# A change to a kernel

A Trainium2 kernel in raw Bass. Each change is traced through the code before it is run; then its result is given, and at the end why.

## The inputs

From the reference program:

~~~python
kernel_name = 'mk_seq_postln_d2_jaxref_r4_e9c903'
~~~

The reference program's inputs, by name, type and shape:

~~~text
L0_attn_x: float32 [8, 512, 256]
L0_attn_Wqkv: float32 [256, 768]
L0_attn_Wproj: float32 [256, 256]
L0_attn_bproj: float32 [256]
L0_attn_alpha: float32 [16]
L0_attn_beta: float32 [16]
L0_attn_gamma: float32 [16]
L0_attn_A: float32 [4, 32, 32]
L0_attn_Wphi1: float32 [4, 32, 16]
L0_attn_bphi1: float32 [4, 16]
L0_attn_Wphi2: float32 [4, 16, 4]
L0_attn_bphi2: float32 [4, 4]
L0_attn_Wpsi1: float32 [4, 32, 32]
L0_attn_bpsi1: float32 [4, 32]
L0_attn_ln_g: float32 [4, 32]
L0_attn_ln_b: float32 [4, 32]
L0_attn_Wpsi2: float32 [4, 32, 4]
L0_attn_bpsi2: float32 [4, 4]
L0_attn_mixing: float32 [4]
L0_attn_temp_scale: float32 []
L0_ffn_slot_query: float32 [1, 16, 256]
L0_ffn_d_Wq: float32 [256, 256]
L0_ffn_d_Wk: float32 [256, 256]
L0_ffn_d_Wv: float32 [256, 256]
L0_ffn_d_Wo: float32 [256, 256]
L0_ffn_d_bq: float32 [256]
L0_ffn_d_bk: float32 [256]
L0_ffn_d_bv: float32 [256]
L0_ffn_d_bo: float32 [256]
L0_ffn_c_Wq: float32 [256, 256]
L0_ffn_c_Wk: float32 [256, 256]
L0_ffn_c_Wv: float32 [256, 256]
L0_ffn_c_Wo: float32 [256, 256]
L0_ffn_c_bq: float32 [256]
L0_ffn_c_bk: float32 [256]
L0_ffn_c_bv: float32 [256]
L0_ffn_c_bo: float32 [256]
L0_ffn_e_ln_g: float32 [16, 256]
L0_ffn_e_ln_b: float32 [16, 256]
L0_ffn_e_W1: float32 [16, 256, 1024]
L0_ffn_e_b1: float32 [16, 1024]
L0_ffn_e_Wg: float32 [16, 256, 1024]
L0_ffn_e_bg: float32 [16, 1024]
L0_ffn_e_W2: float32 [16, 1024, 256]
L0_ffn_e_b2: float32 [16, 256]
L1_attn_Wq: float32 [256, 256]
L1_attn_Wk: float32 [256, 256]
L1_attn_Wv: float32 [256, 256]
L1_attn_Wo: float32 [256, 256]
L1_attn_gn_weight: float32 [256]
L1_attn_gn_bias: float32 [256]
L1_ffn_wqkv: float32 [2, 256, 1536]
L1_ffn_q_scale: float32 [2, 64]
L1_ffn_k_scale: float32 [2, 64]
L1_ffn_wo: float32 [2, 512, 256]
L1_ffn_ln_g: float32 [2, 256]
L1_ffn_ln_b: float32 [2, 256]
L1_ffn_w1: float32 [2, 256, 1364]
L1_ffn_b1: float32 [2, 1364]
L1_ffn_w2: float32 [2, 682, 256]
L1_ffn_b2: float32 [2, 256]
~~~

## The kernel

This version passes the check below. Parts that the changes do not touch are left out, as marked.

~~~python
import concourse.bass as bass
from concourse import mybir
from contextlib import ExitStack
F32 = mybir.dt.float32
BF16 = mybir.dt.bfloat16
ACT = mybir.ActivationFunctionType
ALU = mybir.AluOpType
AX = mybir.AxisListType
P = 128
SEQS, TOKENS, CH = 8, 512, 256
TILES = TOKENS // P
CHUNKS = CH // P
EPS = 1e-5
def split(ap, *sizes):
    names = "abcd"[:len(sizes)]
    return ap.rearrange(f"p ({' '.join(names)}) -> p {' '.join(names)}", **dict(zip(names, sizes)))
# ... lines 17 to 24 left out
        self.e, self.s, self.continues, self.seen = e, s, continues, {}
    def wait_ge(self, sem, value):
        if isinstance(sem, str):
            value += self.continues.get(sem, ("", 0))[1] if value else 0
            sem = self.s[sem]
        if value > self.seen.get(id(sem), 0):
            self.seen[id(sem)] = value
            self.e.wait_ge(sem, value)
class Chain:
    def __init__(self, sem):
        self.sem, self.n = sem, 0
    def up(self):
        self.n += 1
        return self.sem
class Ring:
    def __init__(self, banks, uses, counts):
        self.banks, self.place, self.uses, self.counts = banks, {u: n for n, u in enumerate(uses)}, uses, counts
# ... lines 42 to 47 left out
        kind, unit, index = self.uses[n]
# ... lines 49 to 52 left out
        self.arena, self.at, self.end = arena, at, end
    def take(self, n):
        at = self.at
# ... lines 56 to 58 left out
UNITS, UNIT, HALF, HD1, H1 = 32, 4, 8, 16, 16
STACK, ROWS = 96, 8
LAG = 2
def tasks1():
    at = {(u, t): [] for u in range(-LAG, UNITS) for t in range(TILES)}
    gates = iter(range(9))
    for u in range(-1, 5):
        for t in (1, 3):
            for k in gates:
                at[u, t].append(("gate", 0, k))
                break
    for k in range(SEQS):
        if k + 1 < SEQS:
            for h in (0, 1):
                for side in (0, 1):
                    at[4 * k + 2 * h, side].append(("qk", 2 * k + 2 + h, side))
            for t, step in enumerate(((4 * k + 1, 0), (4 * k + 1, 2), (4 * k + 1, 3), (4 * k + 3, 1))):
# ... lines 76 to 85 stand in the diff
            if k + 1 < SEQS:
                at[4 * k + 4, 0].append(("apply", b, 0))
                at[4 * k + 4, 1].append(("turn0", b, 0))
                at[4 * k + 4, 3].append(("turn1", b, 0))
    for n, step in enumerate(((3, 0), (3, 2), (3, 3))):
        at[step].append(("slot", 0, n))
    return at
GATE_IN, GATE_OUT = (1, 2, 3, 4, 5, 6, 8, 12, 14), (2, 3, 4, 5, 6, 7, 9, 13, 15)
# ... lines 94 to 100 stand in the diff
    def layout1(self):
        nc, r = self.nc, Columns(self.arena, self.R, self.END)
        self.w1qkv = split(r.take(1536), CHUNKS, 3, CH)
        self.whole = [r.take(2 * TOKENS) for _ in range(2)]
        self.parts = [split(r.take(3 * TOKENS // 2).bitcast(BF16), 3, TOKENS) for _ in range(2)]
        self.rows16 = [r.take(TOKENS // 2).bitcast(BF16) for _ in range(2)]
        values = [r.take(TILES * H1 * 32)]
        self.ex = [split(r.take(UNIT * TOKENS), UNIT, TOKENS) for _ in range(3)]
        values.append(r.take(TILES * H1 * 32))
        self.values = [split(v, TILES, H1, 32) for v in values]
        self.stack = [r.take(2 * UNIT * TOKENS // 2) for _ in range(4)]
        self.shift16 = [split(r.take(TILES * ROWS * UNIT // 2).bitcast(BF16), TILES, ROWS, UNIT) for _ in range(4)]
        self.maxima = [r.take(32) for _ in range(2)]
        assert r.at >= self.R + 11296 + 2048 * EARLY2
        self.w1proj = split(r.take(1024), 4, CH)
        setup = r.take(160)
        self.alpha = setup[:, 0:2]
        self.beta16 = split(setup[:, 2:34].bitcast(BF16)[:, 0:48], 3, H1)
        self.brest = split(setup[:, 40:72], 2, H1)
        self.factor = split(r.take(32), 4, SEQS)
        self.sums = [r.take(4 * TOKENS) for _ in range(2)]
# ... lines 122 to 124 left out
        r.at = here
        g = r.take(16 + 9 * P)
        self.wqk = split(r.take(1024), CHUNKS, H1, 2 * HD1)
        self.g_mean = split(g[:, 0:16], CHUNKS, SEQS)
        self.g_flat = g[:, 0:16]
        self.g_area = [g[:, 16 + i * P:16 + (i + 1) * P] for i in range(9)]
        self.meet, self.const = split(r.take(512), CHUNKS, 256), r.take(16)[:, 0:2]
        once = self.sums[1]
        self.slot_w = [split(once[:, at:at + 512], CHUNKS, CH) for at in (0, 512)]
        self.q_blk, self.q_T = split(once[:, 1024:1536], CHUNKS, 16, 16), split(once[:, 1536:1568], CHUNKS, 16)
        self.stacks_dram = nc.dram_tensor("stacks", (2 * SEQS, 2, STACK, HALF * TOKENS), BF16).ap()
        self.shift_dram = nc.dram_tensor("shifts", (UNITS, ROWS * UNIT, TOKENS), BF16).ap()
# ... lines 137 to 152 left out
    def tensor1(self, e, w):
# ... lines 154 to 156 left out
        before = None
        for u, t in self.steps1():
            for j in range(UNIT):
                n = u + LAG
                if n < UNITS:
                    k = (n * TILES + t) * UNIT + j
                    stack = split(self.stack[n % 4].bitcast(BF16), 2, UNIT, TOKENS)
# ... lines 164 to 166 left out
                    e.matmul(self.psum[:, k % 3], stack[0:STACK, 0, j, t * P:(t + 1) * P], stack[0:STACK, 1, j, :],
                             start=True, stop=True).then_inc(s["a_max"], 1)
                if u >= 0:
                    k = (u * TILES + t) * UNIT + j
                    stack = split(self.stack[u % 4].bitcast(BF16), 2, UNIT, TOKENS)
                    w.wait_ge("a_shl%d" % (u % 4), 16 * (u // 4 + 1))
                    if k >= 2:
                        w.wait_ge("a_e", k - 1)
                    e.matmul(self.psum[:, 3 + k % 2], stack[:, 1, j, t * P:(t + 1) * P], stack[:, 0, j, :],
                             start=True, stop=True).then_inc(s["a_exp"], 1)
# ... lines 177 to 184 left out
        for kind, unit, index in TAIL:
# ... lines 186 to 189 left out
    def tensor1_values(self, e, w, u, t):
        s, b, g, k = self.s, u // 4, u % 4, u * TILES + t
        ex, v, bank = self.ex[k % 3], self.values[b % 2], self.psum[:, 5 + u % 2]
        w.wait_ge("a_e", 4 * k + 4)
        w.wait_ge("a_vr", 4 * b + 4)
# ... lines 195 to 198 left out
        i.then_inc(s["a_av"], 1)
    def tensor1_task(self, e, w, kind, unit, index):
        s = self.s
        if kind not in MISC:
# ... lines 203 to 205 left out
        if emptied and emptied[0] == "a_gated":
            w.wait_ge("a_gated", GATE_OUT[emptied[1] - 1])
        elif emptied and emptied[0] == "slot":
            w.wait_ge(("s_blk", "s_met", "s_con")[emptied[1]], 1)
        elif emptied:
            w.wait_ge(*emptied)
        if kind == "qk":
            b, c = divmod(unit, 2)
            w.wait_ge("l_wqkv", 16)
# ... lines 215 to 217 left out
            i.then_inc(s["a_qk"], 1)
        elif kind == "v":
# ... lines 220 to 222 left out
            i.then_inc(s["a_v"], 1)
        elif kind == "shift":
# ... lines 225 to 228 left out
            i.then_inc(s["a_shift"], 1)
        elif kind == "proj":
            sums = self.sums[unit % 2]
            w.wait_ge("a_scale", 4 * unit + 4)
            w.wait_ge("l_wproj", 16)
# ... lines 234 to 236 left out
            i.then_inc(s["a_proj"], 1)
        elif kind == "turn0" or kind == "turn1":
            c = 1 if kind == "turn1" else 0
            w.wait_ge("a_norm", unit + 1)
# ... lines 241 to 245 left out
        elif kind == "slot":
            flat = lambda ap: ap.rearrange("p h s -> p (h s)")
            w.wait_ge("l_slot", 32)
# ... lines 249 to 259 left out
    def tensor1_gate(self, e, w, k, bank):
        s, S = self.s, self.S
        ax, hid, phi, psi, dev, sq, rs, pg, psi2 = self.g_area
        qk = ax
        w.wait_ge("a_gated", GATE_IN[k])
        w.wait_ge("l_small", 16)
        if k == 0:
            w.wait_ge("l_wqk", 16)
# ... lines 268 to 288 left out
        i.then_inc(s["a_gate"], 1)
    def scalar1(self, e, w):
# ... lines 291 to 293 left out
        for u, t in self.steps1():
            if u >= 0:
                ex = self.ex[(u * TILES + t) % 3]
                for j in range(UNIT):
                    k = (u * TILES + t) * UNIT + j
                    w.wait_ge("a_exp", k + 1)
                    if u * TILES + t >= 3:
                        w.wait_ge("a_av", u * TILES + t - 2)
                    e.activation(ex[:, j], self.psum[:, 3 + k % 2], ACT.Exp).then_inc(s["a_e"], 1)
            if t == 1 and 0 <= u + 1 < UNITS:
                n = u + 1
                w.wait_ge("a_shift", n + 1)
                if n >= 2:
                    w.wait_ge("a_sho%d" % (n % 2), 16 * (n // 2))
                e.activation(self.rows16[n % 2][0:ROWS * UNIT], self.psum[0:ROWS * UNIT, 7], ACT.Copy).then_inc(s["a_rows"], 1)
            for task in self.at1[u, t]:
                self.scalar1_task(e, w, *task)
        for kind, unit, index in TAIL:
# ... lines 312 to 315 left out
    def scalar1_task(self, e, w, kind, unit, index):
        s, S, bank = self.s, self.S, self.psum[:, 7]
        if kind == "qk":
            n = 2 * unit + index
            w.wait_ge("a_qk", n + 1)
# ... lines 321 to 325 left out
            if index == 0:
                w.wait_ge("a_setup", 1)
                e.activation(whole, bank, ACT.Copy, scale=self.alpha[:, unit % 2:unit % 2 + 1]).then_inc(s["a_whole"], 1)
            else:
                e.activation(whole, bank, ACT.Copy).then_inc(s["a_whole"], 1)
        elif kind == "v":
            w.wait_ge("a_v", 4 * unit + index + 1)
            w.wait_ge("a_made_p", 2)
            if unit >= 2:
                w.wait_ge("a_av", 16 * (unit - 1))
            e.activation(self.values[unit % 2][:, index, :, 0:HD1], split(bank[:, 0:CH], H1, HD1), ACT.Copy).then_inc(s["a_vr"], 1)
        elif kind == "turn1":
            w.wait_ge("a_put1", unit + 1)
            e.activation(self.xT[:, unit, 1, 1:], bank, ACT.Copy).then_inc(s["a_xTa"], 1)
        elif kind == "slot" and index == 1:
            w.wait_ge("s_mm", 2)
            e.activation(self.meet.rearrange("p a b -> p (a b)"), bank, ACT.Copy).then_inc(s["s_met"], 1)
# ... lines 343 to 348 stand in the diff
                w.wait_ge("a_gate", 2)
                w.wait_ge("l_small", 16)
                e.activation(hid, bank[:, 0:P], ACT.Silu, bias=S("a_bphi1")).then_inc(s["a_gated"], 1)
            elif index == 6:
                w.wait_ge("a_gated", 9)
                e.activation(sq, rs, ACT.Sqrt).then_inc(s["a_gated"], 1)
                w.wait_ge("a_gated", 11)
                e.activation(pg, dev, ACT.Gelu).then_inc(s["a_gated"], 1)
    def vector1(self, e, w):
        s, S = self.s, self.S
        own = self.own1 = Chain(s["a_dve"])
        w.wait_ge("l_keep", 16)
        e.tensor_scalar(self.alpha, S("a_alpha"), HD1 ** -0.5 / 0.72, None, ALU.mult).then_inc(s["a_setup"], 1)
        e.tensor_copy(self.ident16, self.ident).then_inc(own.up(), 1)
# ... lines 363 to 367 left out
        before = None
        for u, t in self.steps1():
            n = u + LAG
            if n < UNITS:
                mx = split(self.maxima[n % 2][:, 0:16], TILES, UNIT)
                for j in range(UNIT):
                    k = (n * TILES + t) * UNIT + j
                    w.wait_ge("a_max", k + 1)
                    e.tensor_reduce(mx[:, t, j:j + 1], self.psum[:, k % 3], AX.X, ALU.max, negate=True).then_inc(s["a_m"], 1)
# ... lines 377 to 381 left out
            if t == TILES - 1 and n < UNITS:
                self.vector1_shift(e, w, n)
        self.vector1_aside(e, w, UNITS - 1)
        for kind, unit, index in TAIL:
# ... lines 386 to 389 left out
    def vector1_setup(self, e, w):
        s, S, own = self.s, self.S, self.own1
        beta, rest = self.beta16, self.brest
        e.tensor_copy(beta[:, 0], S("a_beta")).then_inc(own.up(), 1)
        w.wait_ge(own.sem, own.n)
        e.tensor_tensor(rest[:, 0], S("a_beta"), beta[:, 0], ALU.subtract).then_inc(own.up(), 1)
        w.wait_ge(own.sem, own.n)
        e.tensor_copy(beta[:, 1], rest[:, 0]).then_inc(own.up(), 1)
        w.wait_ge(own.sem, own.n)
# ... lines 399 to 409 stand in the diff
            for n in range(3):
                e.tensor_copy(self.shift16[g][:, :, 2 + n], repeated(beta[:, n, 4 * g:4 * g + 4], TILES)).then_inc(own.up(), 1)
    def vector1_aside(self, e, w, u):
        s, b, g = self.s, u // 4, u % 4
        w.wait_ge("a_av", 4 * u + 4)
        if g == 0 and b >= 2:
            w.wait_ge("a_proj", 4 * (b - 1))
        e.tensor_copy(self.sums[b % 2][:, g * TOKENS:(g + 1) * TOKENS], self.psum[:, 5 + u % 2]).then_inc(s["a_out"], 1)
    def vector1_shift(self, e, w, n):
        s, own, g = self.s, self.own1, n % 4
        mx, rest = (split(self.maxima[n % 2][:, at:at + 16], TILES, UNIT) for at in (0, 16))
        out = self.shift16[g]
        w.wait_ge("a_m", 16 * (n + 1))
        e.tensor_tensor(mx, mx, repeated(self.S("a_beta")[:, 4 * g:4 * g + 4], TILES), ALU.subtract).then_inc(own.up(), 1)
        if n >= 4:
            w.wait_ge("a_shift", n - 3)
        w.wait_ge(own.sem, own.n)
        e.tensor_copy(out[:, :, 0], mx).then_inc(own.up(), 1)
        w.wait_ge(own.sem, own.n)
        e.tensor_tensor(rest, mx, out[:, :, 0], ALU.subtract).then_inc(own.up(), 1)
        w.wait_ge(own.sem, own.n)
        e.tensor_copy(out[:, :, 1], rest).then_inc(s["a_prep"], 1)
    def vector1_task(self, e, w, kind, unit, index):
        s, own, bank = self.s, self.own1, self.psum[:, 7]
        if kind == "qk" and unit < 2:
            self.cut1(e, w, own, s["a_cutv"], unit, index)
        elif kind == "inverse":
            w.wait_ge("a_den_l", 16 * (unit + 1))
            e.reciprocal(self.few, self.few).then_inc(s["a_inv"], 1)
        elif kind == "scale":
            sums = self.sums[unit % 2]
            w.wait_ge("a_inv_l", 64 * (unit + 1))
            w.wait_ge("a_gated", 15)
            for g in (2 * index, 2 * index + 1):
                cols = slice(g * TOKENS, (g + 1) * TOKENS)
                e.scalar_tensor_tensor(sums[:, cols], sums[:, cols], self.factor[:, g, unit:unit + 1], self.dens[:, cols],
                                       ALU.mult, ALU.mult).then_inc(s["a_scale"], 1)
        elif kind == "proj":
            x = self.x_nat[:, unit, index]
            w.wait_ge("a_proj", 4 * unit + index + 1)
            w.wait_ge("a_bias", unit + 1)
            e.tensor_tensor(x, x, bank[:, 0:CH], ALU.add).then_inc(s["a_x"], 1)
        elif kind == "norm":
            self.stats_of(e, w, "a_x", [4 * unit + t + 1 for t in range(TILES)], self.norm1[unit % 2], self.x_nat[:, unit], s["a_stat"])
        elif kind == "apply":
            w.wait_ge("a_rstd", unit + 1)
            self.normalise(e, self.norm1[unit % 2], self.x_nat[:, unit], s["a_norm"])
        elif kind == "turn0":
            w.wait_ge("a_put0", unit + 1)
            e.tensor_copy(self.xT[:, unit, 0, 1:], bank).then_inc(s["a_xTd"], 1)
        elif kind == "gate":
            self.vector1_gate(e, w, index, bank)
        elif kind == "slot" and index == 0:
            head_of = split(self.S("head_of"), CHUNKS, 16)
            w.wait_ge("s_mm", 1)
            for f in range(CHUNKS):
                e.tensor_scalar(self.q_T[:, f], bank[:, f * 16:f * 16 + 16], self.S("d_bq")[:, f:f + 1], 0.25, ALU.add, ALU.mult).then_inc(own.up(), 1)
# ... lines 467 to 470 left out
        elif kind == "slot" and index == 2:
            w.wait_ge("s_mm", 3)
            e.tensor_copy(self.const, bank[:, 0:2]).then_inc(s["s_con"], 1)
    def cut1(self, e, w, own, done, half, side):
        s, n = self.s, 2 * half + side
        whole, left, part = self.whole[n % 2][:, 0:TOKENS], self.whole[n % 2][:, TOKENS:], self.parts[n % 2]
        w.wait_ge("a_whole", n + 1)
        if n >= 2:
            w.wait_ge("a_st%d" % (n % 2), 48 * (n // 2))
        e.tensor_copy(part[:, 0], whole).then_inc(own.up(), 1)
        w.wait_ge(own.sem, own.n)
        e.tensor_tensor(left, whole, part[:, 0], ALU.subtract).then_inc(own.up(), 1)
        w.wait_ge(own.sem, own.n)
        e.tensor_copy(part[:, 1], left).then_inc(own.up(), 1)
        w.wait_ge(own.sem, own.n)
        e.tensor_tensor(part[:, 2], left, part[:, 1], ALU.subtract).then_inc(done, 1)
# ... lines 487 to 500 stand in the diff
            e.tensor_scalar(phi[0:16], bank[0:16, 0:P], S("a_bphi2")[0:16], None, ALU.add).then_inc(gated, 1)
        elif k == 3:
            e.tensor_copy(hid, bank[:, 0:P]).then_inc(gated, 1)
        elif k == 4:
            e.tensor_scalar(psi, bank[:, 0:P], S("a_bpsi1"), None, ALU.add).then_inc(gated, 1)
        elif k == 5:
            e.scalar_tensor_tensor(dev, bank[:, 0:P], -1.0 / 32, psi, ALU.mult, ALU.add).then_inc(gated, 1)
            w.wait_ge(gated, 7)
            e.tensor_tensor(sq, dev, dev, ALU.mult).then_inc(gated, 1)
        elif k == 6:
            e.tensor_scalar(rs, bank[:, 0:P], 1.0 / 32, EPS, ALU.mult, ALU.add).then_inc(gated, 1)
            w.wait_ge(gated, 10)
            e.reciprocal(rs, sq).then_inc(own.up(), 1)
            w.wait_ge(own.sem, own.n)
            e.tensor_tensor(dev, dev, rs, ALU.mult).then_inc(own.up(), 1)
            w.wait_ge(own.sem, own.n)
            e.tensor_scalar(dev, dev, S("a_lng"), S("a_lnb"), ALU.mult, ALU.add).then_inc(gated, 1)
        elif k == 7:
            e.tensor_scalar(psi2[0:16], bank[0:16, 0:P], S("a_bpsi2")[0:16], None, ALU.add).then_inc(gated, 1)
            w.wait_ge(gated, 13)
            e.tensor_tensor(psi2[0:16], psi2[0:16], phi[0:16], ALU.mult).then_inc(own.up(), 1)
            w.wait_ge(own.sem, own.n)
            e.tensor_scalar(psi2[0:16], psi2[0:16], S("a_temp")[0:16], S("a_mix")[0:16], ALU.mult, ALU.mult).then_inc(gated, 1)
        elif k == 8:
            e.scalar_tensor_tensor(self.factor, split(bank[:, 0:32], 4, SEQS), 1.0, spread(S("a_gamma"), [P, 4, SEQS]), ALU.add, ALU.mult).then_inc(gated, 1)
    def gpsimd1(self, e, w):
        s = self.s
        own = self.ownp1 = Chain(s["a_pool"])
        for n in range(2):
# ... lines 530 to 535 stand in the diff
            for task in self.at1[u, t]:
                self.gpsimd1_task(e, w, *task)
        for kind, unit, index in TAIL:
            if kind == "s":
                self.gpsimd2_slot(e, w, unit)
            else:
                self.gpsimd1_task(e, w, kind, unit, index)
    def gpsimd1_task(self, e, w, kind, unit, index):
        s, own = self.s, self.ownp1
        if kind == "qk" and unit >= 2:
            self.cut1(e, w, own, s["a_cutp"], unit, index)
        elif kind == "v" and index == 0:
            w.wait_ge("n%d" % unit, 16)
            w.wait_ge("l_small", 16)
            e.tensor_tensor(self.x_nat[:, unit], self.x_nat[:, unit], repeated(self.S("a_bproj"), TILES), ALU.add).then_inc(s["a_bias"], 1)
        elif kind == "gather":
            rows = self.sums[unit % 2][HD1:P:32]
            w.wait_ge("a_out", 4 * unit + 4)
            w.wait_ge("a_gated", 15)
# ... lines 555 to 560 left out
        elif kind == "inverse":
            w.wait_ge("a_inv", unit + 1)
            e.dma_start(self.dens_dram[unit, 1].rearrange("j t -> (j t)").rearrange("(p n) -> p n", p=P), self.few).then_inc(s["a_inv_s"], 16)
            w.wait_ge("a_inv_s", 16 * (unit + 1))
            for j in range(4):
                e.dma_start(self.dens[32 * j:32 * j + 32], self.dens_dram[unit, 1, j:j + 1].to_broadcast([32, 4 * TOKENS])).then_inc(s["a_inv_l"], 16)
        elif kind == "norm":
            w.wait_ge("a_stat", unit + 1)
# ... lines 569 to 594 stand in the diff
        w.wait_ge("a_st1", 48 * (half + 1))
        if u >= 4:
            w.wait_ge("a_exp", 16 * (u - 3))
        for side in range(2):
            e.dma_start(split(self.stack[u % 4].bitcast(BF16), 2, UNIT * TOKENS)[0:STACK, side],
                        self.stacks_dram[half, side, :, g2 * UNIT * TOKENS:(g2 + 1) * UNIT * TOKENS]).then_inc(s["a_fetch%d" % (u % 4)], 16)
    def sync1_task(self, e, w, kind, unit, index):
        s = self.s
        if kind != "qk":
            return
        n = 2 * unit + index
        if n < 4:
            w.wait_ge("a_cutv", n + 1)
        else:
            w.wait_ge("a_cutp", n - 3)
        part = self.parts[n % 2]
        to = self.stacks_dram[unit, index].rearrange("(n d) (h t) -> n (d h) t", d=HD1, h=HALF)
        if index == 0:
            runs = ((0, part[:, 0:3]), (3, part[:, 0:2]), (5, part[:, 0:1]))
        else:
            runs = ((0, repeated(part[:, 0], 3)), (3, repeated(part[:, 1], 2)), (5, part[:, 2:3]))
        for at, src in runs:
            e.dma_start(to[at:at + src.shape[1]].rearrange("n q t -> q n t"), src).then_inc(s["a_st%d" % index], 16)
# ... lines 618 to 621 left out
TAIL = [("apply", 6, 0), ("gather", 7, 0), ("turn0", 6, 0), ("turn1", 6, 0), ("s", 0, 0), ("s", 1, 0), ("inverse", 7, 0), ("s", 2, 0), ("scale", 7, 0), ("scale", 7, 1),
        ("proj", 7, 0), ("proj", 7, 1), ("s", 3, 0), ("proj", 7, 2), ("proj", 7, 3), ("norm", 7, 0), ("s", 4, 0), ("apply", 7, 0), ("s", 5, 0), ("turn0", 7, 0), ("turn1", 7, 0),
        ("s", 6, 0), ("s", 7, 0), ("s", 8, 0), ("s", 9, 0)]
class Block2:
    SEMS = ["l_slot", "l_dw", "l_cw", "l_eb", "s_mm", "s_blk", "s_met", "s_con", "s_sc", "s_turn", "s_take", "s_add", "s_neg", "s_norm", "s_gath", "s_exp", "s_aT", "s_bias",
            "h_mm", "h_v", "h_p", "h_hT", "h_zero", "q_mm", "q_x", "x_up", "x_act", "x_turn", "x_hidT", "x_down", "x_back", "x_mul", "x_out",
            "k_mm", "k_kv", "c_kb", "c_vb", "c_vo", "c_cp", "c_sc", "c_sub", "c_exp", "c_rden", "c_mul", "c_turn", "c_aT", "c_av", "c_x"]
    SEMS += ["l_e%d" % n for n in range(RING2)]
# ... lines 630 to 664 left out
    def tensor2_slot(self, e, w, n):
        s, ps, a, b, c = self.s, self.psum, n, n - 1, n - 2
        if n == 0:
            w.wait_ge("a_m", 512)
            w.wait_ge("s_met", 1)
            w.wait_ge("s_con", 1)
        for t in range(2):
# ... lines 672 to 679 left out
            if 0 <= b < SEQS:
# ... lines 681 to 683 left out
                else:
                    w.wait_ge("a_e", 512)
# ... lines 686 to 699 left out
        for unit in units:
# ... lines 701 to 834 left out
        unit = 6 + 4 * q + place
# ... lines 836 to 863 left out
        for unit in units:
# ... lines 865 to 919 left out
    def vector2_slot(self, e, w, n):
# ... lines 921 to 940 left out
        if a < SEQS:
            own = self.own1
            for t in range(2):
                w.wait_ge("s_exp", 2 * a + t + 1)
                e.reciprocal(st[:, 8 + t:9 + t], st[:, 4 + t:5 + t]).then_inc(own.up(), 1)
                w.wait_ge(own.sem, own.n)
                e.tensor_scalar(work[:, t], work[:, t], st[:, 8 + t:9 + t], None, ALU.mult).then_inc(s["s_norm"], 1)
    def vector2(self, e, w):
        s, S, ps, own = self.s, self.S, self.psum, self.own1
        o, h, tmp, st = self.o2, self.h2, self.tmp2, self.st2
        w.wait_ge("h_mm", 1)
        e.tensor_tensor(tmp, ps[:, 6, 0:256], S("d_bv"), ALU.add).then_inc(s["h_v"], 1)
        e.tensor_copy(self.chosen[0:EXPERTS], spread(self.ident[0:EXPERTS, 0:EXPERTS], [EXPERTS, EXPERTS, 32])).then_inc(own.up(), 1)
# ... lines 954 to 956 left out
        e.tensor_tensor(o, ps[:, 0, 0:256], S("d_bo"), ALU.add).then_inc(own.up(), 1)
        w.wait_ge(own.sem, own.n)
        e.tensor_tensor(o, o, S("slot"), ALU.add).then_inc(s["h_v"], 1)
        w.wait_ge("h_v", 3)
        e.bn_stats(st[:, 0:6], o).then_inc(own.up(), 1)
# ... lines 962 to 966 left out
        e.tensor_scalar(h, o, st[:, 6:7], st[:, 8:9], ALU.subtract, ALU.mult).then_inc(own.up(), 1)
        w.wait_ge(own.sem, own.n)
        e.tensor_tensor(h, h, S("e_lng"), ALU.mult).then_inc(own.up(), 1)
        w.wait_ge(own.sem, own.n)
        e.tensor_tensor(h, h, S("e_lnb"), ALU.add).then_inc(s["h_v"], 1)
# ... lines 972 to 994 left out
        for n, (bias, scale) in enumerate((("c_bk", 0.25), ("c_bv", 1.0))):
# ... lines 996 to 1004 left out
        for n in range(SEQS + 2):
            a, b, c = n, n - 1, n - 2
            if 0 <= b < SEQS:
                x, den, rden = self.s2[b % 3][:, 0:1024], self.s2[b % 3][:, 1088:1152], self.s2[b % 3][:, 1152:1216]
                w.wait_ge("c_exp", b + 1)
                e.tensor_reduce(den, split(x, 64, SLOTS2), AX.X, ALU.add).then_inc(own.up(), 1)
                w.wait_ge(own.sem, own.n)
                e.reciprocal(rden, den).then_inc(s["c_rden"], 1)
            if a < SEQS:
# ... lines 1014 to 1016 left out
                e.tensor_reduce(split(mx, 4, 16), scores, AX.X, ALU.max).then_inc(own.up(), 1)
# ... lines 1018 to 1021 left out
            if 0 <= c < SEQS:
                for pair in range(2):
# ... lines 1024 to 1026 left out
                    e.tensor_tensor(y, y, split(ps[:, 6 + pair], 2, 256), ALU.add).then_inc(s["c_x"], 1)
# ... lines 1028 to 1031 left out
    def gpsimd2_slot(self, e, w, n):
        c = n - 2
        if c >= 0:
            w.wait_ge("s_take", c + 1)
            e.tensor_tensor(self.x_nat[:, c], self.x_nat[:, c], repeated(self.S("c_bo"), TILES), ALU.add).then_inc(self.s["s_bias"], 1)
    def gpsimd2(self, e, w):
        s, st, own = self.s, self.st2, self.ownp1
        e.memset(self.padded, 0.0).then_inc(s["h_zero"], 1)
        w.wait_ge("h_p", 1)
        e.tensor_scalar(st[:, 9:10], st[:, 7:8], EPS, None, ALU.add).then_inc(s["h_p"], 1)
# ... lines 1042 to 1045 left out
        for n in range(SEQS + 2):
# ... lines 1047 to 1050 left out
            if n >= 1 and n - 1 < SEQS:
# ... lines 1052 to 1055 left out
                e.tensor_scalar(small[:, 40:44], mv[:, :, 0], -1.0, None, ALU.mult).then_inc(own.up(), 1)
# ... lines 1057 to 1066 left out
    def sync2(self, e, w):
        s = self.s
        w.wait_ge("a_av", 4 * UNITS)
        w.wait_ge("a_st0", 48 * 16)
        w.wait_ge("a_st1", 48 * 16)
        for n in ("d_Wv", "d_Wo"):
            e.dma_start(self.W2[n], split(self.dram[n], CHUNKS, CH)).then_inc(s["l_dw"], 16)
        for n in ("c_Wq", "c_Wk", "c_Wv", "c_Wo"):
            e.dma_start(self.W2[n], split(self.dram[n], CHUNKS, CH)).then_inc(s["l_cw"], 16)
# ... lines 1076 to 1082 left out
        for n, name in enumerate(("e_b1", "e_bg")):
            e.dma_start(self.e_bias[n][0:EXPERTS], self.dram[name]).then_inc(s["l_eb"], 16)
# ... lines 1085 to 1091 left out
    def expert2(self, e, o):
        m, x = ORDER2[o]
        e.dma_start(self.ring2[o % RING2], self.dram[m][x]).then_inc(self.s["l_e%d" % (o % RING2)], 16)
H3, HD3 = 8, 32
SLOTS3 = SEQS + 3
class Block3:
    SEMS = ["l_r", "l_decay"]
    CONTINUES = {
# ... lines 1100 to 1106 stand in the diff
        ring = Columns(self.arena, self.ring2_at, self.R + 22336)
        self.wq3, self.wkv3, self.wo3 = split(ring.take(512), CHUNKS, CH), split(ring.take(1024), CHUNKS, 2 * CH), split(ring.take(512), CHUNKS, CH)
        self.decay3 = [split(ring.take(1024), CHUNKS, TOKENS) for _ in range(2)]
        low = Columns(self.arena, self.R, self.R + 8224)
        self.a3 = [split(low.take(4 * TOKENS), 4, TOKENS) for _ in range(2)]
        self.qk3 = [split(r.take(2048), 2, CHUNKS, TOKENS) for r in (ring, low)]
        nat = [r.take(2048) for r in (ring, low)]
        self.kn3, self.vn3 = ([split(n[:, at:at + 1024], TILES, CH) for n in nat] for at in (0, 1024))
# ... lines 1115 to 1125 left out
        self.ring3 = Ring([0, 1], uses, {
            "turn0": ("r_xTb", 1, 1, 1), "turn1": ("r_xTa", 1, 1, 1), "q": ("r_qk", 4, 1, 1), "k": ("r_qk", 4, 3, 1), "st": ("r_mask", 2, 1, 1),
            "nat": ("r_vn", 2, 1, 1), "kt": ("r_kn", 2, 1, 1), "stat": ("r_mean", 2, 1, 1), "wo": ("r_x", 2, 1, 1)})
# ... lines 1129 to 1198 left out
    def tensor3_own(self, e, w, b, g):
        qk = self.qk3[b % 2]
# ... lines 1201 to 1214 left out
    def tensor3_y(self, e, w, b, g):
        qk, vn, a, s3, bank = self.qk3[b % 2], self.vn3[b % 2], self.a3[g], self.state3[g], self.psum[:, 6 + g]
        if b:
            w.wait_ge("r_yn", 2 * (b - 1) + g + 1)
# ... lines 1219 to 1236 left out
    def tensor3_out(self, e, w, b, pair):
        yn = self.yn3[b % 2]
        w.wait_ge("r_yn", 2 * b + 2)
# ... lines 1240 to 1245 left out
    def tensor3_turn(self, e, w, b):
        w.wait_ge("r_norm", b + 1)
# ... lines 1248 to 1255 left out
    def scalar3_slot(self, e, w, n):
        if n >= 3:
            b = n - 3
            w.wait_ge("r_put0", b + 1)
            e.activation(self.xT[:, b, 0, 1:], self.psum[:, self.ring3.bank(("turn0", b, 0))], ACT.Copy).then_inc(self.s["r_xTb"], 1)
            w.wait_ge("r_put1", b + 1)
            e.activation(self.xT[:, b, 1, 1:], self.psum[:, self.ring3.bank(("turn1", b, 0))], ACT.Copy).then_inc(self.s["r_xTa"], 1)
        if n < SEQS:
            if n >= 2:
                w.wait_ge("r_y", 2 * (n - 1))
            for pair in range(2):
                w.wait_ge("r_nat", 2 * n + pair + 1)
                e.activation(self.vn3[n % 2][:, 2 * pair:2 * pair + 2], split(self.psum[:, self.ring3.bank(("nat", n, pair))], 2, CH), ACT.Copy).then_inc(self.s["r_vn"], 1)
            for g in range(2):
                w.wait_ge("r_kt", 2 * n + g + 1)
                e.activation(self.kn3[n % 2][:, :, g * P:(g + 1) * P], split(self.psum[:, self.ring3.bank(("kt", n, g))], TILES, P), ACT.Copy).then_inc(self.s["r_kn"], 1)
# ... lines 1272 to 1324 left out
        own, st = self.own1, self.st3[g]
# ... lines 1326 to 1332 left out
        own, st = self.own1, self.st3[g]
# ... lines 1334 to 1338 left out
        e.tensor_tensor(st[:, 11:12], st[:, 9:10], st[:, 10:11], ALU.subtract).then_inc(self.s["r_var"], 1)
    def vector3_normed(self, e, w, b, g):
        own, st, S = self.own1, self.st3[g], self.S
# ... lines 1342 to 1350 left out
        e.tensor_scalar(self.yn3[b % 2][:, g], self.psum[:, 6 + g], st[:, 14:15], st[:, 16:17], ALU.mult, ALU.add).then_inc(self.s["r_yn"], 1)
# ... lines 1352 to 1364 left out
        own, s3 = self.ownp1, self.state3[g]
# ... lines 1366 to 1370 left out
        own, st = self.ownp1, self.st3[g]
# ... lines 1372 to 1397 left out
    for since, kind, index in PARTS_MLP[(slot - MLP_FIRST) % MLP_STEP][part - 1]:
# ... lines 1399 to 1402 left out
class Block4:
    SEMS = ["m_shifted", "l_wqk4", "l_wv4", "l_wo4", "l_w1", "l_w2", "l_rot", "t_qa", "t_rn", "m_hTa", "m_gelu", "m_half", "m_hp", "m_gate", "m_lin", "m_w2"]
# ... lines 1405 to 1417 left out
        small = Columns(self.arena, self.small_from, self.small_from + 3152)
# ... lines 1419 to 1451 left out
        kind, m, index = self.ring4.uses[place]
# ... lines 1453 to 1577 left out
        for m, kind, index in mlp_pieces(slot, part):
# ... lines 1579 to 1647 left out
        at, pr, rden = 0 if i % TILES else P, split(self.probs[i % 2][:, 0:2048], H4, 2 * P), self.probs[i % 2][:, 2064:2072]
# ... lines 1649 to 1670 left out
        at = 0 if i % TILES else P
# ... lines 1672 to 1679 left out
        at = 0 if i % TILES else 1
# ... lines 1681 to 1685 left out
        s, S = self.s, self.S
        for m, kind, index in mlp_pieces(slot, part):
# ... lines 1688 to 1739 left out
        at = 0 if i % TILES else P
# ... lines 1741 to 1750 left out
        at, rn = 0 if i % TILES else P, self.work4[i % 2][:, 2064:2072]
# ... lines 1752 to 1794 left out
        at = 0 if i % TILES else 1
# ... lines 1796 to 1799 left out
    def vector4_mlp(self, e, w, slot, part):
        s, S, own = self.s, self.S, self.own1
# ... lines 1802 to 1809 left out
        for m, kind, index in mlp_pieces(slot, part):
# ... lines 1811 to 1830 left out
            if kind == "back" and not index:
                w.wait_ge("m_back0", m + 1)
                e.tensor_copy(self.xT[:, b, 0, 1:], bank).then_inc(s["m_yTd"], 1)
            elif kind == "hT" and not index:
                w.wait_ge("m_hp", 2 * m + 1)
                w.wait_ge("l_late", 16)
                e.tensor_scalar(self.hT[:, 0], bank, S(f"l_g{l}")[:, 0:1], S(f"l_b{l}")[:, 0:1], ALU.mult, ALU.add).then_inc(s["m_hTd"], 1)
            elif kind == "lin":
                w.wait_ge("m_lin", 6 * m + LIN_AT[index] + 1)
                w.wait_ge("m_gelu", 6 * m + index + 1)
                e.scalar_tensor_tensor(self.hidden[index], bank[:, 0:self.hidden[index].shape[1]], split(S(f"b_1{l}"), 2, HID_TILES)[:, 0, index:index + 1], self.hidden[index],
                                       ALU.add, ALU.mult).then_inc(s["m_hid"], 1)
    def gpsimd4(self, e, w):
        s, own = self.s, self.ownp1
        self.gpsimd4_rotary(e, w, 0)
        for n in range(SLOTS4):
            if n == TILES4 // 2 - 3:
                self.gpsimd4_rotary(e, w, 1)
            if n < TILES4:
# ... lines 1850 to 1852 left out
                e.tensor_scalar(ss, ss, 1e-24, None, ALU.max).then_inc(own.up(), 1)
# ... lines 1854 to 1858 left out
                for side in range(2):
                    x = work[:, 512 * side:512 * side + 512]
                    w.wait_ge("t_rot", 2 * n + side + 1)
                    e.tensor_tensor(x, x, work[:, 1024 + 512 * side:1536 + 512 * side], ALU.add).then_inc(s["t_qa"], 1)
# ... lines 1863 to 1866 left out
        for at, scales in ((0, rot[:, 1024:1152]), (512, rot[:, 1152:1280])):
            table = split(rot[:, at:at + 512], TILES, 2 * HD4)
            e.tensor_tensor(table, table, repeated(scales, TILES), ALU.mult).then_inc(self.s["t_rotary"], 1)
    def gpsimd4_mlp(self, e, w, slot):
        s = self.s
        for m in range(MLPS):
# ... lines 1873 to 1883 left out
            elif r == 1:
# ... lines 1885 to 1887 left out
                e.tensor_tensor(x, x, repeated(self.S(f"b_2{l}"), TILES), ALU.add).then_inc(s["m_bias"], 1)
# ... lines 1889 to 1891 left out
    def sync4(self, e, w):
# ... lines 1893 to 1902 left out
        for b in range(SEQS):
            w.wait_ge("r_norm", b + 1)
            e.dma_start(self.kept_dram[b], self.x_nat[:, b].rearrange("p t c -> p (t c)")).then_inc(s["x%d" % b], 16)
# ... lines 1906 to 1940 left out
    def store4(self, e, w, b):
        w.wait_ge("f_norm", b + 1)
        e.dma_start(self.out[b].rearrange("(t p) c -> p t c", p=P), self.x_nat[:, b]).then_inc(self.s["x%d" % b], 16)
class Program(Block1, Block2, Block3, Block4):
    SEMS = ["l_keep", "l_small", "l_late", "l_wqkv", "l_wproj", "l_wqk", "edge"] + [n % b for n in ("x%d", "n%d") for b in range(SEQS)]
    COLUMNS = 206 * 256 + 448
    def __init__(self, nc, dram, small_at, out):
        self.nc, self.dram, self.small_at, self.out = nc, dram, small_at, out
    def build(self):
# ... lines 1950 to 1953 left out
        with ExitStack() as ctx:
            self.s = {n: ctx.enter_context(nc.semaphore(n)) for names in (Program.SEMS, *(block.SEMS for block in blocks)) for n in names}
            self.s.update({n: self.s[earlier] for n, (earlier, _) in continues.items()})
            self.arena = ctx.enter_context(nc.sbuf_tensor("arena", [P, self.COLUMNS], F32))
            self.psum = ctx.enter_context(nc.psum_tensor("banks", [P, 8, 512], F32))
# ... lines 1959 to 1966 left out
    def layout(self):
        r = Columns(self.arena, 0, self.COLUMNS)
        self.x_nat = split(r.take(SEQS * TILES * CH), SEQS, TILES, CH)
        self.xT = split(r.take(SEQS * CHUNKS * (TOKENS + 1)), SEQS, CHUNKS, TOKENS + 1)
        self.pieces = {"keep": r.take(self.dram["keep"].shape[-1])}
        self.half, self.ident16 = r.take(64), r.take(64).bitcast(BF16)
        self.small_from = r.at
        self.pieces["small"] = r.take(self.dram["small"].shape[-1])
        self.pieces["late"] = r.take(self.dram["late"].shape[-1])
# ... lines 1976 to 1981 left out
    def S(self, name):
        group, at, n = self.small_at[name]
        return self.pieces[group][:, at:at + n]
    def tensor(self, e, w):
        w.wait_ge("edge", 2)
        self.tensor1(e, w)
        self.tensor2(e, w)
# ... lines 1989 to 1995 stand in the diff
        self.scalar4(e, w)
    def vector(self, e, w):
        self.vector1(e, w)
        self.vector2(e, w)
        self.vector3(e, w)
        self.vector4(e, w)
    def gpsimd(self, e, w):
        e.memset(self.xT[:, :, :, 0:1], 0.0).then_inc(self.s["edge"], 1)
        e.memset(self.half, -0.5).then_inc(self.s["edge"], 1)
        w.wait_ge("edge", 2)
        self.gpsimd1(e, w)
        self.gpsimd2(e, w)
        self.gpsimd3(e, w)
        self.gpsimd4(e, w)
    def sync(self, e, w):
        s, d = self.s, self.dram
        xT = split(d["xT"], SEQS, CHUNKS, TOKENS)
# ... lines 2013 to 2037 stand in the diff
            w.wait_ge(name, values[t])
            e.bn_stats(stats[:, t], x[:, t]).then_inc(own.up(), 1)
        w.wait_ge(own.sem, own.n)
        for t in range(TILES):
            i = e.bn_aggr(mv[:, t], stats[:, t])
        i.then_inc(done, 1)
    def rsqrt(self, e, w, small, done):
        own, mv = self.ownp1, split(small[:, 24:32], TILES, 2)
        e.tensor_scalar(small[:, 36:40], mv[:, :, 1], EPS, None, ALU.add).then_inc(own.up(), 1)
# ... lines 2047 to 2061 left out
def _constants():
# ... lines 2063 to 2069 left out
    out["ones5"] = _padded(np.ones((5, 1), f4), (32, 1)).repeat(1, 1)
    out["ones5"] = np.concatenate([np.zeros((96, 1), f4), out["ones5"]])
    out["head_of"] = np.stack([((c * 128 + p)[:, None] // 16 == np.arange(16)[None, :]) for c in (0, 1)], 1).astype(f4).reshape(128, 32)
# ... lines 2073 to 2099 left out
def _layouts(inp):
    import numpy as np
    I = {k: np.asarray(v) for k, v in inp.items()}
# ... lines 2103 to 2105 left out
    L = {k[7:]: v for k, v in I.items() if k.startswith("L1_ffn_")}
# ... lines 2107 to 2110 left out
    big, small = {}, {}
# ... lines 2112 to 2145 left out
        small[n] = col2(D[n])
    for n in ("d_bv", "d_bo", "c_bo"):
        small[n] = bc(D[n])
# ... lines 2149 to 2162 left out
    for l in range(2):
# ... lines 2164 to 2176 left out
        qk = np.stack([L["q_scale"][l], L["k_scale"][l]])
# ... lines 2178 to 2184 left out
    at, groups = {}, {}
# ... lines 2186 to 2189 left out
        at[n] = (group, sum(q.shape[1] for q in parts), a.shape[1])
# ... lines 2191 to 2194 left out
def kernel(**inputs):
# ... lines 2196 to 2199 left out
    dram = {n: nc.dram_tensor(f"in_{n}", a.shape, mybir.dt.float32, kind="ExternalInput").ap() for n, a in arrays.items()}
# ... lines 2201 to 2204 left out
~~~

## The check

Each version is built for the chip and then run in the instruction-level simulator with its race detector on. The run must end, and the outputs must be finite and agree with the reference within bounds. A version can fail by a data race, a semaphore race, a deadlock, NaN or inf, wrong values, a read of memory that it has not written, or a refusal by the build. The simulator fills memory that was never written with NaN and refuses most reads of bytes that still belong to an earlier tile. The race detector takes semaphore waits and drains, with what follows from them, as order. Queue order serves between TensorE's matmuls and transposes, except in the row-tile case below; on another engine it does not order a compute instruction's write after an earlier compute instruction's read, whatever the distance. It also counts as data races, when nothing orders them, two engines on one PSUM bank and 32-partition quadrant, reads included; two matmuls from different row tiles of one tiling mode into one bank and quadrant; and two Pool instructions in which different Q7 cores both read or both write the same 16 partitions, the cores being counted from each operand's start partition. A wait on an engine's compute instruction covers its earlier compute instructions. Most reads of SBUF or PSUM bytes last written under another tensor's name are refused, padding included.

## Change 1, to the kernel above

~~~diff
--- before.py
+++ after.py
@@ -76,10 +76,10 @@
                 at[step].append(("v", k + 1, t))
         if k:
             b = k - 1
-            at[4 * k, 1].append(("gather", b, 0))
-            at[4 * k, 3].append(("inverse", b, 0))
-            at[4 * k + 1, 2].append(("scale", b, 0))
-            at[4 * k + 1, 3].append(("scale", b, 1))
+            at[4 * k, 0].append(("gather", b, 0))
+            at[4 * k + 1, 1].append(("inverse", b, 0))
+            at[4 * k + 2, 0].append(("scale", b, 0))
+            at[4 * k + 2, 1].append(("scale", b, 1))
             for t, step in enumerate(((4 * k + 2, 3), (4 * k + 3, 0), (4 * k + 3, 2), (4 * k + 3, 3))):
                 at[step].append(("proj", b, t))
             at[4 * k + 3, 3].append(("norm", b, 0))
@@ -94,7 +94,7 @@
 EARLY1 = [("qk", 0, 0), ("qk", 0, 1), ("qk", 1, 0), ("qk", 1, 1), ("v", 0, 0), ("v", 0, 1), ("v", 0, 2), ("v", 0, 3)]
 MISC = ("qk", "v", "shift", "gate", "slot", "proj", "turn0", "turn1")
 class Block1:
-    SEMS = ["a_made_v", "a_made_p", "a_setup", "a_max", "a_exp", "a_av", "a_shift", "a_qk", "a_v", "a_proj", "a_put0", "a_put1", "a_gate", "a_e", "a_whole", "a_vr",
+    SEMS = ["a_made_p", "a_setup", "a_max", "a_exp", "a_av", "a_shift", "a_qk", "a_v", "a_proj", "a_put0", "a_put1", "a_gate", "a_e", "a_whole", "a_vr",
             "a_rows", "a_xTa", "a_m", "a_prep", "a_out", "a_scale", "a_x", "a_xTd", "a_cutv", "a_cutp", "a_gated", "a_inv", "a_stat", "a_rstd", "a_norm", "a_bias",
             "a_dve", "a_pool", "a_st0", "a_st1", "a_fetch0", "a_fetch1", "a_fetch2", "a_fetch3", "a_shl0", "a_shl1", "a_shl2", "a_shl3", "a_sho0", "a_sho1",
             "a_den_s", "a_den_l", "a_inv_s", "a_inv_l"]
@@ -343,6 +343,13 @@
         elif kind == "gate":
             ax, hid, phi, psi, dev, sq, rs, pg, psi2 = self.g_area
             if index == 0:
+                for b in range(SEQS):
+                    w.wait_ge("x%d" % b, 16)
+                    for c in range(CHUNKS):
+                        n = 2 * b + c
+                        spare = self.ex[n // 4][:, n % 4] if n < 12 else split(self.sums[0], 4, TOKENS)[:, n % 4]
+                        i = e.activation(spare, self.xT[:, b, c, 1:], ACT.Copy, scale=1.0 / TOKENS, accum_out=self.g_mean[:, c, b:b + 1])
+                i.then_inc(s["a_gated"], 1)
                 w.wait_ge("a_gate", 1)
                 e.activation(ax[0:32], bank[0:32, 0:P], ACT.Copy).then_inc(s["a_gated"], 1)
             elif index == 1:
@@ -399,11 +406,6 @@
         e.tensor_tensor(rest[:, 1], rest[:, 0], beta[:, 1], ALU.subtract).then_inc(own.up(), 1)
         w.wait_ge(own.sem, own.n)
         e.tensor_copy(beta[:, 2], rest[:, 1]).then_inc(own.up(), 1)
-        for n in range(4):
-            stack = self.stack[n]
-            e.memset(stack[STACK:P, 0:UNIT * TOKENS // 2], 0.0).then_inc(s["a_made_v"], 1)
-            e.tensor_copy(split(stack.bitcast(BF16), 2, UNIT * TOKENS)[STACK:P, 1],
-                          S("ones5")[STACK:P].to_broadcast([P - STACK, UNIT * TOKENS])).then_inc(s["a_made_v"], 1)
         w.wait_ge(own.sem, own.n)
         w.wait_ge("a_made_p", 6)
         for g in range(4):
@@ -487,14 +489,7 @@
     def vector1_gate(self, e, w, k, bank):
         s, S, own, gated = self.s, self.S, self.own1, self.s["a_gated"]
         ax, hid, phi, psi, dev, sq, rs, pg, psi2 = self.g_area
-        if k == 0:
-            for b in range(SEQS):
-                w.wait_ge("x%d" % b, 16)
-                e.tensor_reduce(self.g_mean[:, :, b], self.xT[:, b, :, 1:], AX.X, ALU.add).then_inc(own.up(), 1)
-            w.wait_ge(own.sem, own.n)
-            e.tensor_scalar(self.g_flat, self.g_flat, 1.0 / TOKENS, None, ALU.mult).then_inc(gated, 1)
-            return
-        if k == 1:
+        if k < 2:
             return
         w.wait_ge("a_gate", k + 1)
         if k == 2:
@@ -530,6 +525,15 @@
             e.memset(self.values[n], 1.0).then_inc(s["a_made_p"], 1)
         for g in range(4):
             e.memset(self.shift16[g], 0.0).then_inc(s["a_made_p"], 1)
+        w.wait_ge("l_keep", 16)
+        for n in range(4):
+            stack = self.stack[n]
+            w.wait_ge("a_made_p", 6 + 2 * n)
+            e.memset(stack[STACK:P, 0:UNIT * TOKENS // 2], 0.0).then_inc(s["a_made_p"], 1)
+            w.wait_ge("a_made_p", 7 + 2 * n)
+            e.tensor_copy(split(stack.bitcast(BF16), 2, UNIT * TOKENS)[STACK:P, 1],
+                          self.S("ones5")[STACK:P].to_broadcast([P - STACK, UNIT * TOKENS])).then_inc(s["a_made_p"], 1)
+        w.wait_ge("a_made_p", 14)
         for task in EARLY1:
             self.gpsimd1_task(e, w, *task)
         for u, t in self.steps1():
@@ -569,26 +573,45 @@
             self.rsqrt(e, w, self.norm1[unit % 2], s["a_rstd"])
     def sync1(self, e, w):
         s, n_before = self.s, 0
-        for unit in range(2):
-            self.sync1_task(e, w, "qk", unit, 0)
-            self.sync1_task(e, w, "qk", unit, 1)
-            self.fetch1(e, w, 2 * unit)
-            self.fetch1(e, w, 2 * unit + 1)
+        self.load1(e, "x", 1, 2, 3)
+        self.sync1_task(e, w, "qk", 0, 0)
+        self.sync1_task(e, w, "qk", 0, 1)
+        self.load1(e, "x", 4, 5)
+        self.fetch1(e, w, 0)
+        self.fetch1(e, w, 1)
+        self.sync1_task(e, w, "qk", 1, 0)
+        self.sync1_task(e, w, "qk", 1, 1)
+        self.load1(e, "x", 6, 7)
+        e.dma_start(self.wqk, split(self.dram["a_wqk"], CHUNKS, H1, 2 * HD1)).then_inc(s["l_wqk"], 16)
+        self.fetch1(e, w, 2)
+        self.fetch1(e, w, 3)
+        self.load1(e, "n", 0)
+        e.dma_start(self.w1proj, split(self.dram["a_wproj"], 4, CH)).then_inc(s["l_wproj"], 16)
+        self.load1(e, "n", 1, 2, 3, 4, 5, 6, 7)
+        for n, name in enumerate(("d_Wq", "d_WkT")):
+            e.dma_start(self.slot_w[n], split(self.dram[name], CHUNKS, CH)).then_inc(s["l_slot"], 16)
         for u, t in self.steps1():
+            if t == 0 and u >= 1 and u + 3 < UNITS:
+                self.fetch1(e, w, u + 3)
             if t == 1 and 0 <= u + 1 < UNITS:
                 n = u + 1
                 w.wait_ge("a_rows", n + 1)
                 e.dma_start(self.shift_dram[n], self.rows16[n % 2][0:ROWS * UNIT]).then_inc(s["a_sho%d" % (n % 2)], 16)
                 w.wait_ge("a_sho%d" % (n % 2), 16 * (n // 2 + 1))
-                w.wait_ge("a_made_v", 8)
+                w.wait_ge("a_made_p", 14)
                 if n >= 4:
                     w.wait_ge("a_exp", 16 * (n - 3))
                 e.dma_start(split(self.stack[n % 4].bitcast(BF16), 2, UNIT * TOKENS)[STACK:STACK + ROWS, 0],
                             self.shift_dram[n].rearrange("(s j) t -> s (j t)", j=UNIT)).then_inc(s["a_shl%d" % (n % 4)], 16)
             for task in self.at1[u, t]:
                 self.sync1_task(e, w, *task)
-            if t == 1 and u >= 1 and u + 3 < UNITS:
-                self.fetch1(e, w, u + 3)
+    def load1(self, e, kind, *sequences):
+        xT = split(self.dram["xT"], SEQS, CHUNKS, TOKENS)
+        for b in sequences:
+            if kind == "x":
+                e.dma_start(self.xT[:, b, :, 1:], xT[:, b]).then_inc(self.s["x%d" % b], 16)
+            else:
+                e.dma_start(self.x_nat[:, b], self.dram["x"][b].rearrange("(t p) c -> p t c", p=P)).then_inc(self.s["n%d" % b], 16)
     def fetch1(self, e, w, u):
         s, (half, g2) = self.s, divmod(u, 2)
         w.wait_ge("a_st0", 48 * (half + 1))
@@ -1100,7 +1123,7 @@
         "r_pq": ("a_qk", 32), "r_nat": ("a_v", 32), "r_kt": ("a_exp", 512), "r_st": ("a_shift", 32), "r_own": ("a_av", 128), "r_y": ("a_max", 512), "r_stat": ("a_gate", 9),
         "r_wo": ("a_proj", 32), "r_put0": ("a_put0", 16), "r_put1": ("a_put1", 16),
         "r_qk": ("a_m", 512), "r_mask": ("a_out", 32), "r_a": ("a_scale", 32), "r_sq": ("a_cutv", 4), "r_mean": ("a_inv", 8),
-        "r_var": ("a_setup", 1), "r_yn": ("a_made_v", 8), "r_x": ("a_x", 32), "r_sn": ("a_stat", 16), "r_norm": ("a_norm", 8),
+        "r_var": ("a_setup", 1), "r_yn": ("s_con", 1), "r_x": ("a_x", 32), "r_sn": ("a_stat", 16), "r_norm": ("a_norm", 8),
         "r_vn": ("a_vr", 32), "r_kn": ("q_x", 16), "r_xTa": ("a_xTa", 16), "r_xTb": ("a_whole", 40),
         "r_cum": ("a_cutp", 28), "r_rs": ("a_bias", 8), "r_rstd": ("a_rstd", 16)}
     def layout3(self):
@@ -1989,7 +2012,6 @@
         self.tensor3(e, w)
         self.tensor4(e, w)
     def scalar(self, e, w):
-        self.loads(e, w)
         self.scalar1(e, w)
         self.scalar2(e, w)
         self.scalar3(e, w)
@@ -2013,25 +2035,12 @@
         e.dma_start(self.xT[:, 0, :, 1:], xT[:, 0]).then_inc(s["x0"], 16)
         e.dma_start(self.w1qkv, split(d["a_wqkv"], CHUNKS, 3, CH)).then_inc(s["l_wqkv"], 16)
         e.dma_start(self.pieces["keep"], d["keep"]).then_inc(s["l_keep"], 16)
+        e.dma_start(self.pieces["small"], d["small"]).then_inc(s["l_small"], 16)
         self.sync1(e, w)
         e.dma_start(self.pieces["late"], d["late"]).then_inc(s["l_late"], 16)
         self.sync2(e, w)
         self.sync3(e, w)
         self.sync4(e, w)
-    def loads(self, e, w):
-        s, d = self.s, self.dram
-        xT = split(d["xT"], SEQS, CHUNKS, TOKENS)
-        w.wait_ge("l_wqkv", 16)
-        e.dma_start(self.pieces["small"], d["small"]).then_inc(s["l_small"], 16)
-        for b in range(1, SEQS):
-            e.dma_start(self.xT[:, b, :, 1:], xT[:, b]).then_inc(s["x%d" % b], 16)
-        e.dma_start(self.wqk, split(d["a_wqk"], CHUNKS, H1, 2 * HD1)).then_inc(s["l_wqk"], 16)
-        for b in range(SEQS):
-            e.dma_start(self.x_nat[:, b], d["x"][b].rearrange("(t p) c -> p t c", p=P)).then_inc(s["n%d" % b], 16)
-            if b == 0:
-                e.dma_start(self.w1proj, split(d["a_wproj"], 4, CH)).then_inc(s["l_wproj"], 16)
-        for n, name in enumerate(("d_Wq", "d_WkT")):
-            e.dma_start(self.slot_w[n], split(d[name], CHUNKS, CH)).then_inc(s["l_slot"], 16)
     def stats_of(self, e, w, name, values, small, x, done):
         stats, mv, own = split(small[:, 0:24], TILES, 6), split(small[:, 24:32], TILES, 2), self.own1
         for t in range(TILES):
~~~

### Trace

1. Hunks in order.
- `tasks1`: "gather" b moves to step (4k,0), "inverse" to (4k+1,1), "scale" to (4k+2,0) and (4k+2,1). Touches `sums`, `few`, `dens`, `a_out`, `a_scale`.
- `SEMS`: `a_made_v` is dropped.
- `scalar1_task`, gate 0: 16 Copy activations with `accum_out=self.g_mean[:, c, b:b + 1]`, main output into `self.ex[0..2]` and `self.sums[0]`, one `a_gated` increment.
- `vector1_setup`: the fill of `stack` rows 96 to 127 leaves VectorE.
- `vector1_gate`: the k=0 reduce is removed.
- `gpsimd1`: the `stack` fill arrives, counted on `a_made_p` 7 to 14.
- `sync1`: loads of `xT`, `x_nat`, `wqk`, `w1proj`, `slot_w` move here; `fetch1` moves from t=1 to t=0; the wait becomes `a_made_p` 14.
- `CONTINUES`: `r_yn` continues `s_con` at 1.
- `scalar`, `sync`, `loads`: `loads` is removed; the `small` load moves to the sync queue.

2. Place of gate 0. The gate iterator starts at u=-1, t=1, so k=0 sits at (-1,1), k=1 at (-1,3). The `a_gated` count: the new increment gives 1, the `ax` copy 2, Silu 3. This agrees with `GATE_IN` (1,2,3,…) and `GATE_OUT` (2,3,4,…). TensorE reads the means after `w.wait_ge("a_gated", GATE_IN[0])`, which is 1; the increment sits on the last of the 16 activations, and the check lets a wait cover the earlier ones. Counts are unchanged.

3. New writes to `ex`. n=0 writes `ex[0][:, 0]`, n=5 `ex[1][:, 1]`, n=11 `ex[2][:, 3]`, n=12 to 15 `sums[0]` columns 0 to 2047. Shapes are [128, 512] on both sides, all SBUF, fp32. Is the next writer ordered? The first Exp (u=0, t=0, j=0) writes `ex[0][:, 0]` after `a_exp` 1. TensorE issues that matmul at step (0,0), after its tasks of (-1,1) and (-1,3), where it has waited `a_gated` 1 and then `GATE_IN[1]` = 2. So spare writes, `a_gated` 1, TensorE wait, matmul, `a_exp` 1, Exp form a semaphore chain. The lines that place tasks in `tensor1` (177 to 184) are left out; "gate" is in `MISC`, so `tensor1_task` runs it. The write after write is ordered.

4. New writes to `sums[0]`. The first real writer is `vector1_aside` u=0 after `a_av` 4, which TensorE raises later than its `a_gated` wait. `slot_w`, `q_blk`, `q_T` live in `sums[1]`, untouched by the spare writes. `wqk` and `g_area` follow `r.at = here`; lines 122 to 124, which set `here`, are left out. No conflict appears in the printed lines.

5. The accumulator. The Trainium skill, "ScalarE activation tables: per-element evaluation and per-set limits", states that the accumulator output adds the fp32 results along the free dimension; with scale 1/512 that is the mean of 512 tokens. Each activation owns one cell (c, b), 16 cells, so `g_mean` is fully written. Whether the accumulator starts at zero per instruction, the Trainium skill does not say. Could the `x%d` waits hang? `sync1` issues x6, x7 after `sync1_task` qk 1,1, which needs `a_cutv` 4, from `EARLY1` work that ScalarE and VectorE do before the step loop and which needs x0, `l_wqkv`, `l_keep`, Pool's first memsets (`edge` 2 and `a_made_p` 6) and the `a_st` stores issued earlier on the sync queue. No cycle forms.

6. Pool fill of `stack`. `values` memsets give `a_made_p` 1, 2; `shift16` 3 to 6; n=0 waits 6, memset gives 7, waits 7, copy gives 8; n=3 waits 12, 13, ends at 14. Each instruction waits on its predecessor, which closes the rule on Q7 cores over shared partitions, and the wait at 14 precedes later Pool work. The memset covers fp32 columns 0 to 1023 (side 0), the copy side 1, both from partition 96 for input and output. `ones5` was read after `l_keep` on VectorE and is again; its group is set in lines left out. Readers: the exp matmul reads all 128 rows after `a_shl`, whose DMA follows `w.wait_ge("a_made_p", 14)`. The max matmul and `fetch1` touch rows 0 to 95 only. The waits at 2 and 6 still mean the same instructions.

7. Loads on the sync queue. `a_setup` follows `l_keep`; `S("a_alpha")` is read there, and the `l_small` waits in gate and "v" tasks remain. Among these loads each `x%d` and `n%d` has one DMA, wait 16. `l_slot` is waited at its full 32. Pool's early "v" task waits `n0`, issued after `fetch1(3)`, which needs `a_st0`, `a_st1` at 96, dependent on Pool only through its earlier memsets. The removed `loads` took only its `l_wqkv` wait with it, which throttled traffic. Do the loaded regions alias anything written earlier? They were loaded at start with no other wait; some of them are now loaded later, but before their own waits.

8. `fetch1` at t=0. For u=1 it fetches unit 4 into `stack[0]`: half=2, waits `a_st0`, `a_st1` at 144 and `a_exp` 16. The qk tasks for unit 2 sit at (0,0) and (0,1), already issued. u=3: unit 6, half 3, tasks at (2,0), (2,1). u=28: unit 31, half 15, tasks k=6, h=1 at (26,0), (26,1). `a_exp` 16·u is reached at (u−1,3). It needs `a_shl` of unit u−1, issued at (u−2,1). Pool's cut of unit 2 needs no later sync instruction. TensorE needs unit u+3 at step (u+1,0). The same wait covers the max matmul reads of the old unit. Fetches on one `a_fetch` semaphore stay four units apart behind `a_exp`.

9. "gather" at (4k,0). It waits `a_out` 4b+4 = 4k, from `vector1_aside(4k−1)`, which waits `a_av` 16k, the values of (4k−1,3). Does TensorE need Pool's work from that step first? Pool's list at (4k,0) has qk side 0 before gather; at (4k,1) the cut of side 1 now queues behind gather. Its consumer is `fetch1` at (4k+1,0) and TensorE at (4k+2,0). The aside runs about step (4k,0) or (4k,1) on VectorE (lines 377 to 381 left out) and depends only on TensorE values, which depend on `a_e`. For b=0 the `a_gated` 15 wait: gate 8 sits at (3,1), before (4,0). Pool is delayed, not blocked. `gather` b overwrites `few` after inverse b−1, which Pool finished reading behind `a_inv_s`.

10. "inverse" and "scale". VectorE at (4k+1,1) waits `a_den_l` from Pool's (4k,0); Pool then waits `a_inv`. Scale at (4k+2,0), (4k+2,1) waits `a_inv_l` 64(b+1), all four DMAs, and precedes "proj" at (4k+2,3), which waits `a_scale` 4b+4. Is `dens` overwritten under a reader? Inverse b+1 on Pool follows `a_inv` b+2, raised by VectorE after scale b, and that wait covers the scale reads. `sums[b%2]` is next written by aside 4(b+2), behind `a_proj` 4(b+1). `TAIL` order for b=7 is unchanged.

11. `r_yn` on `s_con`. `s_con` gets one increment, by VectorE at slot 2, so base 1 is right. Can an `r_yn` increment meet a wait at 1? Both increments are VectorE's, and TensorE passes `s_con` 1 in `tensor2_slot` n=0, long before block 3 matmuls that `r_yn` depends on. `s_con` is not continued by another printed entry.

12. Weighing. No printed line leads to a failure. The riskiest new access is the spare write into `ex` and `sums[0]`, closed by TensorE's `w.wait_ge("a_gated", GATE_IN[k])` ahead of `a_exp` and `a_av`. Residual risks are the accumulator's start value, the Pool broadcast copy at build, and left-out task placement. The forecast is a pass.

Verdict before the run: it passes the check (chance of passing: 77 in 100).

### Result

The version passed the check. It also gave the right result on a Trainium2 chip.

## Why change 1 passed

A near version failed with a data race:

~~~text
RaceCondition: Serialization hazard (Pool instruction with Q7 core 0 reading SBUF partitions 96-111 then Pool instruction with Q7 core 6 reading SBUF partitions 96-111): the earlier instruction is Pool instruction #20 and engine Pool is only synchronized with Pool instructions through #19 when the current instruction issues; two Q7 cores both reading, or both writing, the same 16 SBUF partitions at the same time can corrupt data and hang the Pool engine (seen on trn2 hardware). Make the Pool engine wait for the earlier instruction's completion before it issues the current one.
Earlier instruction:
[cut]
~~~

From that version to this one:

~~~diff
--- before.py
+++ after.py
@@ -534,4 +534,5 @@
             e.tensor_copy(split(stack.bitcast(BF16), 2, UNIT * TOKENS)[STACK:P, 1],
                           self.S("ones5")[STACK:P].to_broadcast([P - STACK, UNIT * TOKENS])).then_inc(s["a_made_p"], 1)
+        w.wait_ge("a_made_p", 14)
         for task in EARLY1:
             self.gpsimd1_task(e, w, *task)
~~~

The weakest place was the end of the `stack` fill that moved into `gpsimd1`. The rule comes from the check and the message: Pool instructions in which different Q7 cores read the same 16 partitions race unless a wait or an explicit drain orders them, cores being counted from each operand's start partition.

The copy reads `self.S("ones5")[STACK:P]`, which starts at partition 96, so core 0 reads partitions 96-111. An operand starting at partition 0 gives partitions 96-111 to core 6. Inside the loop each instruction waits for its predecessor, but without a closing wait nothing covers the last copy (n=3, increment 14). The message shows exactly that gap: #20 in flight, Pool synchronized only through #19. The printed lines put 2 + 14 = 16 instructions there, so the numbering does not identify #20. It is likely the last copy, and the later instruction is likely the `a_bproj` add of the first "v" task, which waits only on `n0` and `l_small`. On trn2 this has been seen to corrupt data and hang the engine, as the message says; no chip run of the near version is shown.

`w.wait_ge("a_made_p", 14)` before `for task in EARLY1` closes it. Before the change these copies ran on VectorE, which has no Q7 cores.

The trace in hindsight. Step 6 decided it: it counted `a_made_p` to 14 and noted that "the wait at 14 precedes later Pool work". It did not name the read against read on partitions 96-111 that this wait prevents. Step 12 named the spare writes as the riskiest access; the near version's run points at the Pool fill instead.

Steps 3, 4, 6 and 9 rested on left-out lines, and step 7 on a comparison with the old loads. The pass settles the Pool broadcast copy at build and the task placement. The chip run, with its right result, settles the accumulator doubt for this kernel.

To carry over. When work on a partition range that starts above 0 moves to Pool, check that a wait or an explicit drain covers each such instruction, the last of the loop included, before any Pool instruction that reads or writes those partitions from a different start partition.
